# A change to a kernel

A Trainium2 kernel in Tile. Each change is traced through the code before it is run; then its result is given, and at the end why.

## The inputs

From the reference program:

~~~python
kernel_name = 'mk_decoder_preln_d1_seqx_r4_e13d2f'
~~~

The reference program's inputs, by name, type and shape:

~~~text
x: float32 [32, 256, 256]
ctx_1024: float32 [32, 77, 256]
mask_Bx1xSxS2_bk0: bool [32, 1, 256, 77]
L0_attn_Wq: float32 [256, 128]
L0_attn_Wk: float32 [256, 128]
L0_attn_Wv: float32 [256, 256]
L0_attn_Ws: float32 [256, 256]
L0_attn_Wg: float32 [256, 256]
L0_attn_Wo: float32 [256, 256]
L0_attn_qconv_w: float32 [128, 1, 4]
L0_attn_kconv_w: float32 [128, 1, 4]
L0_attn_vconv_w: float32 [256, 1, 4]
L0_attn_gnorm_w: float32 [64]
L0_xattn_W_q: float32 [256, 256]
L0_xattn_W_k: float32 [256, 256]
L0_xattn_W_v: float32 [256, 256]
L0_xattn_W_proj: float32 [256, 256]
L0_xattn_b_proj: float32 [256]
L0_ffn_gate_w: float32 [256, 8]
L0_ffn_Wu: float32 [8, 256, 64]
L0_ffn_Wv: float32 [8, 256, 64]
L0_ffn_Wo: float32 [8, 64, 256]
~~~

## The kernel

This version passes the check below. Parts that the changes do not touch are left out, as marked.

~~~python
import heapq
from collections import defaultdict
from contextlib import ExitStack
import concourse.bass as bass
import concourse.tile as tile
from concourse import mybir
from concourse.bass import ts
from concourse._compat import with_exitstack
F32 = mybir.dt.float32
U8 = mybir.dt.uint8
AF = mybir.ActivationFunctionType
ALU = mybir.AluOpType
AX = mybir.AxisListType
PSUM = bass.MemoryType.PSUM
P = 128
EPS = 1e-5
NEG = -1e10
H, HK, HV, M = 4, 32, 64, 64
ROPE_BASE = 10000.0
XH, XD = 16, 16
QH, NQ = 4, 4
NB, KB = 3, 103
KR = 112
NE, R = 8, 64
C_ID = 0
C_MASK = C_ID + P
C_COS = C_MASK + 3 * P
C_SIN = C_COS + 256
C_BLK = C_SIN + 256
C_REV = C_BLK + QH
C_END = C_REV + NE
PE, DVE, ACT, POOL, SP = "PE", "DVE", "ACT", "POOL", "SP"
RANK_SELF, RANK_CROSS, RANK_EXPERTS = 0.0, -1.0, 3.0
HOP = {PE: 150.0, DVE: 40.0, ACT: 40.0, POOL: 80.0, SP: 60.0}
TAIL = {PE: 170.0, DVE: 80.0, ACT: 105.0, POOL: 40.0}
ISSUE, LANDING = 500.0, 2500.0
def rows128(count, columns):
    return 10 + count * max(2 * columns, 260) / 2.4
def turns(count):
    return count * 109.0
def dve(columns, each=1.17):
    return each * columns
def act(columns, pointer=False):
    return 75 + 0.82 * columns + (80 if pointer else 0)
def pool(columns, each=1.78):
    return 80 + each * columns
CAUSAL, APPLY, AV = 850.0, 800.0, 1000.0
EACH = 190.0
class Event:
    time = None
class Buffer:
    def __init__(self, flow, tag, slot, uses):
        self.flow, self.tag, self.slot, self.uses, self.until = flow, tag, slot, uses, 0.0
        self.tile = None
    def drop(self, at=None):
        self.until = max(self.until, self.flow.finish if at is None else at)
        self.uses -= 1
        if not self.uses:
            self.flow.give(self)
class Take:
    def __init__(self, tag, uses=1):
        self.tag, self.uses = tag, uses
class Flow:
    def __init__(self, slots):
        self.slots = {tag: [(0.0, i) for i in range(n)] for tag, n in slots.items()}
        self.banks = [0.0] * slots["bank"]
        self.free = defaultdict(float)
        self.busy = defaultdict(float)
        self.threads = []
        self.finish = 0.0
        self.count = 0
    def start(self, rank, part):
        self.count += 1
        thread = [rank, self.count, self.finish, part, None, None]
        thread[4] = next(part)
        self.threads.append(thread)
        self.threads.sort(key=lambda t: t[:2])
    def event(self):
        return Event()
    def set(self, event, at=None):
        event.time = self.finish if at is None else at
    def resume(self, thread, value=None):
        self.finish = thread[2]
        try:
            thread[4] = thread[3].send(value)
        except StopIteration:
            self.threads.remove(thread)
    def give(self, buffer):
        if buffer.tag == "bank":
            self.banks[buffer.slot] = buffer.until
        elif buffer.tag == "bank2":
            self.banks[2 * buffer.slot] = self.banks[2 * buffer.slot + 1] = buffer.until
        else:
            heapq.heappush(self.slots[buffer.tag], (buffer.until, buffer.slot))
    def bank(self, tag, hold=False):
        banks = self.banks
        if tag == "bank":
# ... lines 98 to 114 left out
    def settle(self):
        moved = True
        while moved:
            moved = False
            for thread in list(self.threads):
# ... lines 120 to 124 left out
                elif isinstance(wish, Take) and self.slots[wish.tag]:
# ... lines 126 to 128 left out
                    moved = True
    def run(self):
        while True:
            self.settle()
            if not self.threads:
                return
            best = None
            for thread in self.threads:
                if isinstance(thread[4], tuple):
                    engine = thread[4][0]
                    hop = 0.0 if engine == thread[5] else HOP[engine]
                    begin = max(thread[2] + hop, self.free[engine])
                    if len(thread[4]) > 2:
                        got = self.bank(thread[4][2])
                        if not got:
                            continue
                        begin = max(begin, got[0] + HOP[engine])
                    if best is None or begin < best[0]:
                        best = begin, thread
            assert best, "every thread waits"
            begin, thread = best
            engine, ns = thread[4][:2]
            self.free[engine] = begin + ns
            self.busy[engine] += ns
            thread[2] = begin + ns + TAIL.get(engine, 0.0)
            thread[5] = engine
            if engine == SP:
                landing = Event()
                landing.time = begin + ns + LANDING
                self.resume(thread, landing)
            elif len(thread[4]) > 2:
                tag = thread[4][2]
                self.resume(thread, Buffer(self, tag, self.bank(tag, True)[1], 1))
            else:
                self.resume(thread)
@with_exitstack
def decoder_layer(
# ... lines 166 to 181 left out
    xwkT,
    xwvT,
    xwpT,
    bproj,
    gate_w,
    ewu,
    ewv,
    ewo,
    consts,
    out,
):
    nc = tc.nc
    B, T, D = x.shape
    S2 = ctxT.shape[2]
    ND = D // P
    NTT = T // P
    assert (T, D) == (256, 256) and B % 2 == 0
    const = ctx.enter_context(tc.tile_pool(name="const", bufs=1))
    work = ctx.enter_context(tc.tile_pool(name="work", bufs=1))
    small = ctx.enter_context(tc.tile_pool(name="small", bufs=6))
    dram = ctx.enter_context(
        tc.tile_pool(name="dram", bufs=2, space=bass.MemoryType.DRAM)
    )
    psum = ctx.enter_context(tc.tile_pool(name="psum", bufs=1, space=PSUM))
    TOK = [P, NTT, D]
    FEA = [P, ND, T]
    shapes = {
        "bank": (8, [P, 512]), "bank2": (0, [P, 2, 512]), "f": (35, TOK),
        "x": (8, TOK), "cx": (3, [P, ND, S2]), "mk": (3, [P, NTT, S2], U8),
        "h": TOK, "hT_a": FEA, "hT_x": FEA, "hT_e": (1, [P, ND, 2 * T]),
        "y": FEA, "th": FEA, "y2": FEA, "rp": FEA, "qk": FEA,
        "v": TOK, "E": TOK, "ET": FEA, "Rz": FEA, "cp": (4, [P, 2, 3 * P]),
        "okT": FEA, "ok": [P, NTT * H, M], "WT": FEA, "gate": [P, NTT * H, HV],
        "QT": FEA, "Kb": (2, [P, ND, QH, S2]), "V": (1, [S2, NQ, QH * XD]), "Vb": (2, [KR, NQ, NB, QH * XD]),
        "cap": (2, [P, NTT, S2]), "s": (3, [P, XH * S2 + 1]), "eT": (4, [KB, NB, NTT, P]),
        "ao": FEA,
        "esT": (1, [P, NE * R // P, 2 * T]), "wB": (1, [P, 2, 2 * T]), "e_th": [P, 2 * T],
    }
    flow = Flow({tag: s[0] for tag, s in shapes.items() if isinstance(s, tuple)})
    pairs = [psum.tile([P, 2, 512], F32, name=f"pair{i}", bufs=1) for i in range(4)]
    def take(tag, uses=1, name=None):
        shape = shapes[tag]
        kind = tag if isinstance(shape, tuple) else "f"
        buf = yield Take(kind, uses)
        dtype = F32
        if kind == tag:
            dtype = shape[2] if len(shape) > 2 else F32
            shape = shape[1]
        buf.tile = work.tile(
            shape, dtype, tag=f"{kind}{buf.slot}", name=name or tag, bufs=1
        )
        return buf
    def fill(tag, ns):
        buf = yield PE, ns, tag
        buf.tile = pairs[buf.slot] if tag == "bank2" else pairs[buf.slot // 2][:, buf.slot % 2, :]
        return buf
    def more(buf, ns):
        if buf is None:
            return (yield from fill("bank", ns))
        yield PE, ns
        return buf
    cst = const.tile([P, C_END], F32, name="cst")
    ident = cst[:, C_ID : C_ID + P]
    tri = cst[:, C_MASK : C_MASK + P]
    ones = cst[:, C_MASK + P : C_MASK + 2 * P]
    cos = cst[:, C_COS : C_COS + T]
    sin = cst[:, C_SIN : C_SIN + T]
    blk4 = cst[:, C_BLK : C_BLK + QH]
    rev = cst[:, C_REV : C_REV + NE]
    xs, kept = {}, {}
    loaded = [flow.event() for _ in range(B)]
    given = [flow.event() for _ in range(B)]
    attended = [flow.event() for _ in range(B)]
    crossed = [flow.event() for _ in range(B)]
    def fetch_x(n):
        buf = yield from take("x", name="xs")
        yield SP, ISSUE
        xs[n] = buf
        nc.sync.dma_start(out=buf.tile, in_=x[n].rearrange("(t p) d -> p t d", p=P))
        flow.set(loaded[n], flow.finish + 2 * LANDING)
    def fetch_all():
        for n in range(1, B):
            yield from fetch_x(n)
    def fetch_context(n):
        if n >= 3:
            yield attended[n - 3]
        cx = yield from take("cx", 2)
        mk = yield from take("mk")
        yield SP, 2 * ISSUE
        nc.sync.dma_start(out=cx.tile, in_=ctxT[n].rearrange("(c p) k -> p c k", p=P))
        nc.sync.dma_start(out=mk.tile, in_=mask[n, 0].rearrange("(t p) k -> p t k", p=P))
        kept[n] = cx, mk
        flow.set(given[n], flow.finish + LANDING)
    flow.start(0, fetch_x(0))
    flow.run()
    nc.sync.dma_start(out=cst, in_=consts)
    def weight(w, name):
        t = const.tile([P, w.shape[0] // P, w.shape[1]], F32, name=name)
        nc.sync.dma_start(out=t, in_=w.rearrange("(c p) n -> p c n", p=P))
        return t
    wq_s, wk_s = weight(wq, "wq_s"), weight(wk, "wk_s")
    conv = const.tile([P, 4, 4], F32, name="conv")
    nc.sync.dma_start(out=conv[:, 0, :], in_=qconv.rearrange("p o k -> p (o k)"))
    nc.sync.dma_start(out=conv[:, 1, :], in_=kconv.rearrange("p o k -> p (o k)"))
    nc.sync.dma_start(
        out=conv[:, 2:4, :], in_=vconv.rearrange("(c p) o k -> p c (o k)", p=P)
    )
    ws_s, wv_s = weight(ws, "ws_s"), weight(wv, "wv_s")
    wg_s, wo_s = weight(wg, "wg_s"), weight(wo, "wo_s")
    gn = const.tile([P, 1], F32, name="gn")
    for i in range(P // HV):
        nc.sync.dma_start(
            out=gn[i * HV : (i + 1) * HV, :], in_=gnorm.rearrange("(v o) -> v o", o=1)
        )
    xq_s, xk_s = weight(xwqT, "xq_s"), weight(xwkT, "xk_s")
    xv_s, xp_s = weight(xwvT, "xv_s"), weight(xwpT, "xp_s")
    bp = const.tile([P, D], F32, name="bp")
    nc.sync.dma_start(
        out=bp, in_=bproj.rearrange("(o d) -> o d", o=1).to_broadcast([P, D])
    )
    gate_s = weight(gate_w, "gate_s")
    eu_s = const.tile([P, ND, NE, R], F32, name="eu_s")
    ev_s = const.tile([P, ND, NE, R], F32, name="ev_s")
    for c in range(ND):
        nc.sync.dma_start(out=eu_s[:, c], in_=ewu[:, ts(c, P), :].rearrange("e p r -> p e r"))
        nc.sync.dma_start(out=ev_s[:, c], in_=ewv[:, ts(c, P), :].rearrange("e p r -> p e r"))
    NEC = NE * R // P
    eo_s = const.tile([P, NEC, D], F32, name="eo_s")
    nc.sync.dma_start(
        out=eo_s, in_=ewo.rearrange("e r d -> (e r) d").rearrange("(c p) d -> p c d", p=P)
    )
    mhalf = const.tile([P, NTT * H], F32, name="mhalf")
    nc.vector.memset(mhalf, -0.5)
    nc.vector.tensor_scalar(wo_s, wo_s, gn, 0.5, ALU.mult, ALU.mult)
    def halves(ps):
        return ps.rearrange("p (t n) -> p t n", t=2)
    def rsqrt(var, n, scale):
        t = small.tile([P, n], F32, tag=f"rs_t{n}", name="rs_t")
        r = small.tile([P, n], F32, tag=f"rs_r{n}", name="rs_r")
        yield DVE, 80
        nc.vector.tensor_scalar(t, var, scale, EPS, ALU.mult, ALU.add)
        yield POOL, 400 + 155 * n
        nc.gpsimd.tensor_tensor(r, t, mhalf[:, :n], ALU.pow)
        return r
    def turn_to(src, tag, done):
        ps = yield from fill("bank", turns(4))
        pv = halves(ps.tile)
        for c in range(ND):
            for t in range(2):
                nc.tensor.transpose(pv[:, c, ts(t, P)], src[:, t, ts(c, P)], ident)
        done.drop()
        return ps, pv
    def layernorm_T(xt, hT):
        st = small.tile([P, NTT, 6], F32, tag="ln_st", name="ln_st")
        mv = small.tile([P, NTT, 2], F32, tag="ln_mv", name="ln_mv")
        for t in range(NTT):
            yield DVE, 530
            nc.vector.bn_stats(st[:, t, :], xt[:, t, :])
            nc.vector.bn_aggr(mv[:, t, :], st[:, t, :])
        rstd = yield from rsqrt(mv[:, :, 1], NTT, 1.0)
        off = small.tile([P, NTT], F32, tag="ln_off", name="ln_off")
        yield DVE, 80
        nc.vector.scalar_tensor_tensor(off, mv[:, :, 0], -1.0, rstd, ALU.mult, ALU.mult)
        h = yield from take("h", name="ln_h")
        for t in range(NTT):
            yield ACT, act(D) + 160
            nc.scalar.activation(
                h.tile[:, t, :], xt[:, t, :], AF.Identity, bias=off[:, t : t + 1],
                scale=rstd[:, t : t + 1],
            )
        ps, pv = yield from turn_to(h.tile, "hT_ps", h)
        yield ACT, act(512)
        nc.scalar.copy(hT, pv)
        ps.drop()
    def project_T(hT, w, c, ps):
        for d in range(ND):
            nc.tensor.matmul(
                ps, lhsT=w[:, d, ts(c, P)], rhs=hT[:, d, :],
                start=(d == 0), stop=(d == ND - 1),
            )
    def project(hT, w, pv):
        n = w.shape[1]
        for t in range(NTT):
            for d in range(n):
                nc.tensor.matmul(
                    pv[:, t, :], lhsT=hT[:, d, ts(t, P)], rhs=w[:, d, :],
                    start=(d == 0), stop=(d == n - 1),
                )
    def causal_products(lhs, rhs, rows):
        ps = yield from fill("bank2", CAUSAL)
        for first, last, i0, t0 in ((0, 2 * P, 0, 0), (2 * P, 3 * P, P, P)):
# ... lines 373 to 379 left out
        nc.scalar.copy(a.tile[:, :, P : 2 * P], ps.tile[:, :, P : 2 * P])
        yield DVE, dve(4 * P)
        ends = [
            t[:, :, : 3 * P].rearrange("p u (a n) -> p u a n", n=P)[:, :, ::2]
            for t in (a.tile, ps.tile)
        ]
        nc.vector.tensor_tensor(
            ends[0], ends[1], tri.unsqueeze(1).unsqueeze(1).to_broadcast([P, 2, 2, P]), ALU.mult,
        )
        ps.drop()
        return a
    def causal_apply_T(a, v, c, pv):
        for i, first, last, t0 in ((0, 0, 2 * P, 0), (1, 2 * P, 3 * P, P)):
            for u in range(2):
                h = 2 * c + u
                nc.tensor.matmul(
                    pv[64 * u : 64 * u + 64, c, t0:], lhsT=v[:, i, h * M : (h + 1) * M],
                    rhs=a[:, u, first:last], start=(i == 0), stop=(i == 1),
                )
    def self_attention(n):
        rank = RANK_SELF + n
        yield loaded[n]
        xt = xs[n].tile
        hT = yield from take("hT_a", 4)
        yield from layernorm_T(xt, hT.tile)
        ready = [flow.event() for _ in range(2)]
        prods = [None, None]
        normed, valued, gated = flow.event(), flow.event(), flow.event()
        slots, values, gate = {}, {}, {}
        def conv_silu2(ws_, ks, name):
            ps = None
            for u, (w, c) in enumerate(ws_):
                ps = yield from more(ps, rows128(4, T))
                px = halves(ps.tile)
                project_T(hT.tile, w, c, px[:, u, :])
            hT.drop()
            y = yield from take("y")
            for u in range(2):
                yield ACT, act(T, True)
                nc.scalar.activation(
                    y.tile[:, u], px[:, u], AF.Copy, scale=conv[:, ks[u], 3:4]
                )
                for s in range(1, 4):
                    yield DVE, dve(T, 1.5)
                    nc.vector.scalar_tensor_tensor(
                        y.tile[:, u, s:], px[:, u, : T - s],
                        conv[:, ks[u], 3 - s : 4 - s], y.tile[:, u, s:], ALU.mult, ALU.add,
                    )
            ps.drop()
            th = yield from take("th")
            yield ACT, act(512)
            nc.scalar.activation(th.tile, y.tile, AF.Tanh, scale=0.5)
            y2 = yield from take("y2", name=name)
            yield DVE, dve(512)
            nc.vector.scalar_tensor_tensor(y2.tile, th.tile, 1.0, y.tile, ALU.add, ALU.mult)
            th.drop()
            y.drop()
            return y2
        SWAP = [(i + HK // 2) % HK for i in range(HK)]
        def queries_keys():
            y2 = yield from conv_silu2(((wq_s, 0), (wk_s, 0)), (0, 1), "cv_qk")
            y2.uses = 2
            yr = yield from take("rp")
            yield DVE, dve(512)
            nc.vector.stream_shuffle(yr.tile, y2.tile, SWAP)
            y2.drop()
            qk = yield from take("qk")
            yield POOL, pool(512, 2.3)
            nc.gpsimd.tensor_tensor(
                qk.tile, y2.tile, cos.unsqueeze(1).to_broadcast(FEA), ALU.mult
            )
            y2.drop()
            yield DVE, dve(512)
            nc.vector.tensor_tensor(
                yr.tile, yr.tile, sin.unsqueeze(1).to_broadcast(FEA), ALU.mult
            )
            yield POOL, pool(512, 2.3)
            nc.gpsimd.tensor_tensor(qk.tile, qk.tile, yr.tile, ALU.add)
            yr.drop()
            for c in range(2):
                rows = [slice(i * HK, (i + 1) * HK) for i in (2 * c, 2 * c + 1)]
                prods[c] = yield from causal_products(qk.tile[:, 1, :], qk.tile[:, 0, :], rows)
                flow.set(ready[c])
            qk.drop()
        def value():
            y2 = yield from conv_silu2(((wv_s, 0), (wv_s, 1)), (2, 3), "cv_v")
            ps = yield from fill("bank", turns(4))
            pv = halves(ps.tile)
            for t in range(NTT):
                for c in range(ND):
                    nc.tensor.transpose(pv[:, t, ts(c, P)], y2.tile[:, c, ts(t, P)], ident)
            y2.drop()
            values["v"] = v = yield from take("v")
            yield ACT, act(512)
            nc.scalar.activation(v.tile, pv, AF.Copy, scale=0.5)
            ps.drop()
            flow.set(valued)
        def slot_weights():
            ps = yield from fill("bank", rows128(8, 256))
            pv = halves(ps.tile)
            project(hT.tile, ws_s, pv)
            hT.drop()
            slots["E"] = E = yield from take("E", 2)
            yield DVE, dve(512)
            nc.vector.tensor_scalar(E.tile, pv, -32.0, 32.0, ALU.max, ALU.min)
            ps.drop()
            yield ACT, act(512)
            nc.scalar.activation(E.tile, E.tile, AF.Exp)
            ps, pv = yield from turn_to(E.tile, "ET_ps", E)
            slots["ET"] = ET = yield from take("ET")
            yield ACT, act(512)
            nc.scalar.copy(ET.tile, pv)
            ps.drop()
            slots["Rz"] = Rz = yield from take("Rz", name="RzT")
            for c in range(ND):
                yield DVE, 800
                nc.vector.tensor_tensor_scan(
                    Rz.tile[:, c, :], ones[:, :1].to_broadcast([P, T]), ET.tile[:, c, :],
                    0.0, ALU.mult, ALU.add,
                )
            for c in range(ND):
                yield DVE, dve(T, 6.5)
                nc.vector.reciprocal(Rz.tile[:, c, :], Rz.tile[:, c, :])
            flow.set(normed)
        def output_gate():
            ps = yield from fill("bank", rows128(8, 256))
            project(hT.tile, wg_s, halves(ps.tile))
            hT.drop()
            pv = ps.tile.rearrange("p (a v) -> p a v", v=HV)
            gate["g"] = g = yield from take("gate")
            yield ACT, act(512)
            nc.scalar.activation(g.tile, pv, AF.Tanh, scale=0.5)
            yield DVE, dve(512)
            nc.vector.scalar_tensor_tensor(g.tile, g.tile, 1.0, pv, ALU.add, ALU.mult)
            ps.drop()
            flow.set(gated)
        flow.start(rank, slot_weights())
        flow.start(rank, queries_keys())
        flow.start(rank + 0.1, value())
        flow.start(rank + 0.2, output_gate())
        yield ready[0]
        ps = None
        for c in range(ND):
            yield ready[c]
            ps = yield from more(ps, APPLY)
# ... lines 525 to 541 left out
        mx = small.tile([P, NTT * H], F32, tag="ok_mx", name="ok_mx")
        sm = small.tile([P, NTT * H], F32, tag="ok_sm", name="ok_sm")
        rs = small.tile([P, NTT * H], F32, tag="ok_rs", name="ok_rs")
# ... lines 545 to 562 left out
        WT = yield from take("WT")
# ... lines 564 to 567 left out
        rows = [slice(i * M, (i + 1) * M) for i in range(2)]
# ... lines 569 to 585 left out
        ps, pv = yield from turn_to(ovT.tile, "o_ps", ovT)
        po = ps.tile.rearrange("p (a v) -> p a v", v=HV)
        sq = yield from take("rp", name="sq")
        sqv = sq.tile.rearrange("p t (h v) -> p (t h) v", v=HV)
        ss = small.tile([P, NTT * H], F32, tag="o_ss", name="o_ss")
        for i in range(NTT * H):
            yield ACT, EACH + 0.84 * HV
            nc.scalar.activation(
                sqv[:, i, :], po[:, i, :], AF.Square, accum_out=ss[:, i : i + 1]
# ... lines 595 to 597 left out
        ob = yield from take("ok", name="o")
        yield DVE, dve(512)
        nc.vector.tensor_tensor(ob.tile, po, gate["g"].tile, ALU.mult)
        ps.drop()
        gate["g"].drop()
        rstd = yield from rsqrt(ss, NTT * H, 1.0 / HV)
        yield POOL, pool(512)
        nc.gpsimd.tensor_tensor(
            ob.tile, ob.tile, rstd.unsqueeze(2).to_broadcast([P, NTT * H, HV]), ALU.mult
        )
        ps, pv = yield from turn_to(
            ob.tile.rearrange("p (t h) v -> p t (h v)", t=NTT), "oT_ps", ob
        )
        oT = yield from take("WT", name="oT")
        yield ACT, act(512)
        nc.scalar.copy(oT.tile, pv)
        ps.drop()
        ps = yield from fill("bank", rows128(8, 256))
        project(oT.tile, wo_s, halves(ps.tile))
        oT.drop()
        yield DVE, dve(512)
        nc.vector.tensor_tensor(xt, halves(ps.tile), xt, ALU.add)
        ps.drop()
        flow.set(attended[n])
    starts = [KB * i for i in range(NB)]
    WIDE = NB * KB
    assert WIDE == QH * S2 + 1
    spread_v = [
        dram.tile([-(-(NQ * WIDE + KR - KB) * QH * XD // P) * P], F32, name=f"spread_v{i}", bufs=1)
        for i in range(2)
    ]
    def clear():
        n = spread_v[0].shape[0] // P
        buf = yield from take("cp", name="zeros")
        zeros = buf.tile.rearrange("p u n -> p (u n)")[:, :n]
        yield POOL, pool(n)
        nc.gpsimd.memset(zeros, 0.0)
        landed = yield SP, 2 * ISSUE
        for d in spread_v:
            nc.sync.dma_start(out=d.rearrange("(p n) -> p n", p=P), in_=zeros)
        buf.drop(landed.time)
    def diagonal(d):
        step = S2 * QH * XD + XD
        return d[: NQ * QH * step].rearrange("(h s) -> h s", s=step)[
            :, : S2 * QH * XD
        ].rearrange("h (k n) -> k h n", n=QH * XD)[:, :, :XD]
    def blocks(d):
        n = QH * XD
        return bass.AP(
            tensor=d.tensor, offset=d.offset, ap=[[n, KR], [KB * n, NQ * NB], [1, n]]
        )
    def cross_attention(n):
        rank = RANK_CROSS + n
        turned_in, keyed, capped = flow.event(), flow.event(), flow.event()
        made = {}
        def context():
            yield given[n]
            cx, mk = kept.pop(n)
            ps = yield from fill("bank", rows128(8, S2))
            pk = ps.tile[:, : ND * S2].rearrange("p (c k) -> p c k", c=ND)
            for c in range(ND):
                project_T(cx.tile, xk_s, c, pk[:, c, :])
            cx.drop()
            made["K"] = Kb = yield from take("Kb")
            yield DVE, dve(616)
            nc.vector.tensor_tensor(
                Kb.tile,
                pk.unsqueeze(2).to_broadcast([P, ND, QH, S2]),
                blk4.unsqueeze(1).unsqueeze(3).to_broadcast([P, ND, QH, S2]),
                ALU.mult,
            )
            ps.drop()
            flow.set(keyed)
            made["cap"] = cap = yield from take("cap")
            yield DVE, 150
            nc.vector.tensor_scalar(
                cap.tile, mk.tile, 3e38, NEG, ALU.mult, ALU.add
            )
            mk.drop()
            flow.set(capped)
            ps = yield from fill("bank", rows128(4, 256))
            for d in range(ND):
                nc.tensor.matmul(
                    ps.tile[:S2, :D], lhsT=cx.tile[:, d, :], rhs=xv_s[:, d, :],
                    start=(d == 0), stop=(d == ND - 1),
                )
            cx.drop()
            V = yield from take("V")
            yield ACT, act(256)
            nc.scalar.copy(V.tile.rearrange("k q n -> k (q n)"), ps.tile[:S2, :D])
            ps.drop()
            d = spread_v[n % 2]
            landed = yield SP, ISSUE
            nc.sync.dma_start(
                out=diagonal(d), in_=V.tile.rearrange("k q (h n) -> k (q h) n", n=XD)
            )
            V.drop(landed.time)
            yield landed
            made["V"] = Vb = yield from take("Vb")
            landed = yield SP, ISSUE
            nc.sync.dma_start(
                out=Vb.tile.rearrange("k q i n -> k (q i) n"),
                in_=blocks(d),
            )
            flow.set(turned_in, landed.time)
        yield attended[n]
        flow.start(rank, context())
        xt = xs[n].tile
        hT = yield from take("hT_x")
        yield from layernorm_T(xt, hT.tile)
        ps = None
        for c in range(ND):
            ps = yield from more(ps, rows128(4, 256))
            pq = halves(ps.tile)
            project_T(hT.tile, xq_s, c, pq[:, c, :])
        hT.drop()
        QT = yield from take("QT", NTT)
# ... lines 715 to 720 left out
        Kb.uses = cap.uses = NTT
        s, weighted = [None] * NTT, [flow.event() for _ in range(NTT)]
        def weights(t):
            s[t] = buf = yield from take("s", NQ)
            sv = buf.tile[:, : XH * S2].rearrange("p (h k) -> p h k", k=S2)
            yield POOL, 60
            nc.gpsimd.memset(buf.tile[:, XH * S2 :], 0.0)
            for c in range(ND):
                ps = yield from fill("bank2", 620)
                for u in range(2):
                    half = slice(64 * u, 64 * u + 64)
                    nc.tensor.matmul(
                        ps.tile[:, u, : QH * S2], lhsT=QT.tile[half, c, ts(t, P)],
                        rhs=Kb.tile[half, c].rearrange("p h k -> p (h k)"),
                        start=True, stop=True,
                    )
                yield DVE, dve(2 * QH * S2)
                nc.vector.tensor_tensor(
                    sv[:, 8 * c : 8 * c + 8, :].rearrange("p (q h) k -> p q h k", q=2),
                    ps.tile[:, :, : QH * S2].rearrange("p q (h k) -> p q h k", k=S2),
                    cap.tile[:, t, :].unsqueeze(1).unsqueeze(1).to_broadcast([P, 2, QH, S2]),
                    ALU.min,
                )
                ps.drop()
            QT.drop()
            Kb.drop()
            cap.drop()
            mx = small.tile([P, XH], F32, tag="s_mx", name="s_mx")
            sm = small.tile([P, XH], F32, tag="s_sm", name="s_sm")
            rs = small.tile([P, XH], F32, tag="s_rs", name="s_rs")
            yield DVE, dve(XH * S2, 1.09)
            nc.vector.tensor_reduce(mx, sv, AX.X, ALU.max, negate=True)
            for h in range(XH):
                yield ACT, EACH + 0.84 * S2
                nc.scalar.activation(
                    sv[:, h, :], sv[:, h, :], AF.Exp, bias=mx[:, h : h + 1],
                    accum_out=sm[:, h : h + 1],
                )
            yield DVE, 150
            nc.vector.reciprocal(rs, sm)
            yield POOL, pool(XH * S2, 1.73)
            nc.gpsimd.tensor_tensor(
                sv, sv, rs.unsqueeze(2).to_broadcast([P, XH, S2]), ALU.mult
            )
            flow.set(weighted[t])
        for t in range(NTT):
            flow.start(rank + 0.1 * t, weights(t))
        yield POOL, pool(512, 2.2)
        nc.gpsimd.tensor_tensor(xt, xt, bp.unsqueeze(1).to_broadcast(TOK), ALU.add)
        for t in range(NTT):
            yield weighted[t]
        e = []
        for q in range(NQ):
            ps = yield from fill("bank2", turns(NB * NTT))
            flat = ps.tile.rearrange("p a n -> p (a n)")[:KB, : NB * NTT * P]
            pe = flat.rearrange("k (i t q) -> k i t q", i=NB, t=NTT)
            for i in range(NB):
                for t in range(NTT):
                    first = q * QH * S2 + starts[i]
                    nc.tensor.transpose(pe[:, i, t, :], s[t].tile[:, first : first + KB], ident)
            for t in range(NTT):
                s[t].drop()
# ... lines 783 to 789 left out
        ps = None
        for c in range(ND):
            ps = yield from more(ps, AV)
            pa = halves(ps.tile)
# ... lines 794 to 808 left out
        ps.drop()
        ps = yield from fill("bank", rows128(8, 256))
        project(ao.tile, xp_s, halves(ps.tile))
        ao.drop()
        yield DVE, dve(512)
        nc.vector.tensor_tensor(xt, halves(ps.tile), xt, ALU.add)
        ps.drop()
        flow.set(crossed[n])
    J = 2 * NTT
    def experts(n):
        rank = RANK_EXPERTS + n
        hT = yield from take("hT_e")
        for b in range(2):
            yield crossed[n + b]
            yield from layernorm_T(xs[n + b].tile, hT.tile[:, :, b * T : (b + 1) * T])
        def row(tag, k=NE):
            return small.tile([P, J, k], F32, tag=tag, name=tag, bufs=2)
        def wide(a):
            return a.to_broadcast([P, J, NE])
        ps = yield from fill("bank", rows128(4 * J, NE))
        pl = ps.tile[:, : J * NE].rearrange("p (j e) -> p j e", e=NE)
        for j in range(J):
            for d in range(ND):
                nc.tensor.matmul(
                    pl[:, j, :], lhsT=hT.tile[:, d, ts(j, P)], rhs=gate_s[:, d, :],
                    start=(d == 0), stop=(d == ND - 1),
                )
        lg = row("lg")
        yield ACT, act(J * NE)
        nc.scalar.copy(lg, pl)
        ps.drop()
        revb = rev.unsqueeze(1).to_broadcast([P, J, NE])
        def top(l, k):
            m = row(f"tp_m{k}", 1)
            hot = row(f"tp_h{k}")
            first = row(f"tp_f{k}", 1)
            yield DVE, 130
            nc.vector.tensor_reduce(m, l, AX.X, ALU.max)
            yield DVE, 130
            nc.vector.tensor_tensor(hot, l, wide(m), ALU.is_equal)
# ... lines 849 to 884 left out
        wd = dram.tile([NE, 2 * T], F32, tag="wd", name="wd")
        landed = yield SP, ISSUE
# ... lines 887 to 892 left out
        def spread_weights(c):
            wB[c] = wB[c + 1] = buf = yield from take("wB", 2)
            yield spread
            landed = yield SP, 2 * ISSUE
            n = P // R
            for i in range(n):
                nc.sync.dma_start(
                    out=buf.tile[i * R : (i + 1) * R],
                    in_=wd.rearrange("(c i) t -> i c t", i=n)[i, c : c + 2]
                    .unsqueeze(0).to_broadcast([R, 2, 2 * T]),
                )
            flow.set(there[c], landed.time)
            flow.set(there[c + 1], landed.time)
        def chunk(c, done):
            pu = yield from fill("bank", rows128(4, 512))
            project_T(hT.tile, eu_s.rearrange("p d e r -> p d (e r)"), c, pu.tile)
            th = yield from take("e_th")
            yield ACT, act(512)
            nc.scalar.activation(th.tile, pu.tile, AF.Tanh, scale=0.5)
            yield DVE, dve(512)
            nc.vector.scalar_tensor_tensor(th.tile, th.tile, 1.0, pu.tile, ALU.add, ALU.mult)
            pu.drop()
            pv = yield from fill("bank", rows128(4, 512))
            project_T(hT.tile, ev_s.rearrange("p d e r -> p d (e r)"), c, pv.tile)
            hT.drop()
            yield DVE, dve(512)
            nc.vector.tensor_tensor(th.tile, th.tile, pv.tile, ALU.mult)
            pv.drop()
            yield there[c]
            yield POOL, pool(512, 2.3)
            nc.gpsimd.tensor_tensor(sT.tile[:, c, :], th.tile, wB[c].tile[:, c % 2], ALU.mult)
            th.drop()
            wB[c].drop()
            flow.set(done)
        done = [flow.event() for _ in range(NEC)]
        wB, there = {}, [flow.event() for _ in range(NEC)]
        for c in range(0, NEC, 2):
            flow.start(rank, spread_weights(c))
        for c in range(NEC):
            flow.start(rank + 0.01 * c, chunk(c, done[c]))
        for c in range(NEC):
            yield done[c]
        sT.uses = 2
        for b in range(2):
            ps = None
            for t in range(NTT):
                ps = yield from more(ps, rows128(2 * NEC, 256))
                for d in range(NEC):
                    nc.tensor.matmul(
                        halves(ps.tile)[:, t, :], lhsT=sT.tile[:, d, ts(NTT * b + t, P)],
                        rhs=eo_s[:, d, :], start=(d == 0), stop=(d == NEC - 1),
                    )
            sT.drop()
            xt = xs[n + b].tile
            yield DVE, dve(512)
            nc.vector.tensor_tensor(xt, halves(ps.tile), xt, ALU.add)
            ps.drop()
            landed = yield SP, ISSUE
            nc.sync.dma_start(out=out[n + b].rearrange("(t p) d -> p t d", p=P), in_=xt)
            xs[n + b].drop(landed.time)
    def attentions(first):
        for n in range(first, B, 3):
            yield from self_attention(n)
    def crossings(first):
        for n in range(first, B, 2):
            yield from fetch_context(n)
            yield from cross_attention(n)
    def all_experts():
        for n in range(0, B, 2):
            yield from experts(n)
    with tc.manual_schedule():
        flow.start(0, clear())
        flow.start(0, fetch_all())
        for i in range(3):
            flow.start(0, attentions(i))
        for i in range(2):
            flow.start(0, crossings(i))
        flow.start(0, all_experts())
        flow.run()
def _constants():
    import numpy as np
    c = np.zeros((P, C_END), np.float32)
    p = np.arange(P)
    c[:, C_ID : C_ID + P] = np.eye(P)
    tri = (p[None, :] >= p[:, None]).astype(np.float32)
    c[:, C_MASK : C_MASK + 3 * P] = np.concatenate([tri, np.ones((P, P), np.float32), tri], 1)
    half = HK // 2
    f32 = np.float32
    inv = f32(1.0) / f32(ROPE_BASE) ** (np.arange(0, HK, 2, dtype=f32) / f32(HK))
    ang = (np.arange(256, dtype=f32)[None, :] * inv[p % half][:, None]).astype(f32)
    c[:, C_COS : C_COS + 256] = np.cos(ang)
    c[:, C_SIN : C_SIN + 256] = np.where(p % HK < half, -1, 1)[:, None] * np.sin(ang)
    c[p, C_BLK + p % 64 // XD] = 1.0
    c[:, C_REV : C_REV + NE] = NE - np.arange(NE)
    return c
_IN = [
    "x", "ctx_1024", "mask_Bx1xSxS2_bk0",
# ... lines 990 to 994 left out
_TRANSPOSED = {
    "ctx_1024", "L0_xattn_W_q", "L0_xattn_W_k", "L0_xattn_W_v", "L0_xattn_W_proj",
}
def kernel(**inputs):
# ... lines 999 to 1003 left out
    def given(name, a):
        a = np.ascontiguousarray(a)
        arrays[name] = a
        args.append(
            nc.dram_tensor(name, a.shape, mybir.dt.from_np(a.dtype), kind="ExternalInput").ap()
        )
# ... lines 1010 to 1015 left out
    shape = np.asarray(inputs["x"]).shape
    args.append(nc.dram_tensor("out_0_dram", shape, F32, kind="ExternalOutput").ap())
# ... lines 1018 to 1022 left out
~~~

## The check

Each version is built for the chip and then run in the instruction-level simulator with its race detector on. The run must end, and the outputs must be finite and agree with the reference within bounds. A version can fail by a data race, a semaphore race, a deadlock, NaN or inf, wrong values, a read of memory that it has not written, or a refusal by the build. The simulator fills memory that was never written with NaN and refuses most reads of bytes that still belong to an earlier tile. Tile gives a tile its slot at its first write; tiles of one tag take their slots in the order in which the code first writes them, while other ready work may be reordered; a deadlock over slots is found when the kernel is built. The race detector takes semaphore waits and drains, with what follows from them, as order. Queue order serves between TensorE's matmuls and transposes, except in the row-tile case below; on another engine it does not order a compute instruction's write after an earlier compute instruction's read, whatever the distance. It also counts as data races, when nothing orders them, two engines on one PSUM bank and 32-partition quadrant, reads included; two matmuls from different row tiles of one tiling mode into one bank and quadrant; and two Pool instructions in which different Q7 cores both read or both write the same 16 partitions, the cores being counted from each operand's start partition. A wait on an engine's compute instruction covers its earlier compute instructions. Most reads of SBUF or PSUM bytes last written under another tensor's name are refused, padding included.

## Change 1, to the kernel above

~~~diff
--- before.py
+++ after.py
@@ -1,4 +1,5 @@
 import heapq
+import math
 from collections import defaultdict
 from contextlib import ExitStack
 import concourse.bass as bass
@@ -33,7 +34,8 @@
 RANK_SELF, RANK_CROSS, RANK_EXPERTS = 0.0, -1.0, 3.0
 HOP = {PE: 150.0, DVE: 40.0, ACT: 40.0, POOL: 80.0, SP: 60.0}
 TAIL = {PE: 170.0, DVE: 80.0, ACT: 105.0, POOL: 40.0}
-ISSUE, LANDING = 500.0, 2500.0
+ISSUE, LANDING, WIRE = 500.0, 2500.0, 200.0
+ATTENTIONS, CROSSINGS = 4, 2
 def rows128(count, columns):
     return 10 + count * max(2 * columns, 260) / 2.4
 def turns(count):
@@ -206,8 +208,8 @@
     TOK = [P, NTT, D]
     FEA = [P, ND, T]
     shapes = {
-        "bank": (8, [P, 512]), "bank2": (0, [P, 2, 512]), "f": (35, TOK),
-        "x": (8, TOK), "cx": (3, [P, ND, S2]), "mk": (3, [P, NTT, S2], U8),
+        "bank": (8, [P, 512]), "bank2": (0, [P, 2, 512]), "f": (28, TOK),
+        "x": (10, TOK), "cx": (3, [P, ND, S2]), "mk": (3, [P, NTT, S2], U8),
         "h": TOK, "hT_a": FEA, "hT_x": FEA, "hT_e": (1, [P, ND, 2 * T]),
         "y": FEA, "th": FEA, "y2": FEA, "rp": FEA, "qk": FEA,
         "v": TOK, "E": TOK, "ET": FEA, "Rz": FEA, "cp": (4, [P, 2, 3 * P]),
@@ -253,15 +255,16 @@
     given = [flow.event() for _ in range(B)]
     attended = [flow.event() for _ in range(B)]
     crossed = [flow.event() for _ in range(B)]
+    wire = [0.0]
+    def arrival(nbytes):
+        wire[0] = max(wire[0], flow.finish) + nbytes / WIRE
+        return wire[0] + LANDING
     def fetch_x(n):
         buf = yield from take("x", name="xs")
         yield SP, ISSUE
         xs[n] = buf
         nc.sync.dma_start(out=buf.tile, in_=x[n].rearrange("(t p) d -> p t d", p=P))
-        flow.set(loaded[n], flow.finish + 2 * LANDING)
-    def fetch_all():
-        for n in range(1, B):
-            yield from fetch_x(n)
+        flow.set(loaded[n], arrival(4 * P * NTT * D))
     def fetch_context(n):
         if n >= 3:
             yield attended[n - 3]
@@ -271,48 +274,88 @@
         nc.sync.dma_start(out=cx.tile, in_=ctxT[n].rearrange("(c p) k -> p c k", p=P))
         nc.sync.dma_start(out=mk.tile, in_=mask[n, 0].rearrange("(t p) k -> p t k", p=P))
         kept[n] = cx, mk
-        flow.set(given[n], flow.finish + LANDING)
-    flow.start(0, fetch_x(0))
-    flow.run()
-    nc.sync.dma_start(out=cst, in_=consts)
-    def weight(w, name):
+        flow.set(given[n], arrival(4 * P * ND * S2))
+    def rows(w, name):
         t = const.tile([P, w.shape[0] // P, w.shape[1]], F32, name=name)
-        nc.sync.dma_start(out=t, in_=w.rearrange("(c p) n -> p c n", p=P))
-        return t
-    wq_s, wk_s = weight(wq, "wq_s"), weight(wk, "wk_s")
+        return t, w.rearrange("(c p) n -> p c n", p=P)
+    wq_s, wq = rows(wq, "wq_s")
+    wk_s, wk = rows(wk, "wk_s")
+    ws_s, ws = rows(ws, "ws_s")
+    wv_s, wv = rows(wv, "wv_s")
+    wg_s, wg = rows(wg, "wg_s")
+    wo_s, wo = rows(wo, "wo_s")
+    xq_s, xwqT = rows(xwqT, "xq_s")
+    xk_s, xwkT = rows(xwkT, "xk_s")
+    xv_s, xwvT = rows(xwvT, "xv_s")
+    xp_s, xwpT = rows(xwpT, "xp_s")
+    gate_s, gate_w = rows(gate_w, "gate_s")
     conv = const.tile([P, 4, 4], F32, name="conv")
-    nc.sync.dma_start(out=conv[:, 0, :], in_=qconv.rearrange("p o k -> p (o k)"))
-    nc.sync.dma_start(out=conv[:, 1, :], in_=kconv.rearrange("p o k -> p (o k)"))
-    nc.sync.dma_start(
-        out=conv[:, 2:4, :], in_=vconv.rearrange("(c p) o k -> p c (o k)", p=P)
-    )
-    ws_s, wv_s = weight(ws, "ws_s"), weight(wv, "wv_s")
-    wg_s, wo_s = weight(wg, "wg_s"), weight(wo, "wo_s")
     gn = const.tile([P, 1], F32, name="gn")
-    for i in range(P // HV):
-        nc.sync.dma_start(
-            out=gn[i * HV : (i + 1) * HV, :], in_=gnorm.rearrange("(v o) -> v o", o=1)
-        )
-    xq_s, xk_s = weight(xwqT, "xq_s"), weight(xwkT, "xk_s")
-    xv_s, xp_s = weight(xwvT, "xv_s"), weight(xwpT, "xp_s")
     bp = const.tile([P, D], F32, name="bp")
-    nc.sync.dma_start(
-        out=bp, in_=bproj.rearrange("(o d) -> o d", o=1).to_broadcast([P, D])
-    )
-    gate_s = weight(gate_w, "gate_s")
+    mhalf = const.tile([P, NTT * H], F32, name="mhalf")
+    NEC = NE * R // P
     eu_s = const.tile([P, ND, NE, R], F32, name="eu_s")
     ev_s = const.tile([P, ND, NE, R], F32, name="ev_s")
-    for c in range(ND):
-        nc.sync.dma_start(out=eu_s[:, c], in_=ewu[:, ts(c, P), :].rearrange("e p r -> p e r"))
-        nc.sync.dma_start(out=ev_s[:, c], in_=ewv[:, ts(c, P), :].rearrange("e p r -> p e r"))
-    NEC = NE * R // P
     eo_s = const.tile([P, NEC, D], F32, name="eo_s")
-    nc.sync.dma_start(
-        out=eo_s, in_=ewo.rearrange("e r d -> (e r) d").rearrange("(c p) d -> p c d", p=P)
-    )
-    mhalf = const.tile([P, NTT * H], F32, name="mhalf")
-    nc.vector.memset(mhalf, -0.5)
-    nc.vector.tensor_scalar(wo_s, wo_s, gn, 0.5, ALU.mult, ALU.mult)
+    names = "id s q k v conv table g xk xv o xq xp bp gate experts"
+    have = {name: flow.event() for name in names.split()}
+    def loads():
+        def load(name, *pairs, each=ISSUE):
+            n = 0
+            for to, source in pairs:
+                yield SP, each
+                nc.sync.dma_start(out=to, in_=source)
+                n += 4 * math.prod(to.shape)
+            flow.set(have[name], arrival(n))
+        nc.vector.memset(mhalf, -0.5)
+        yield from fetch_x(0)
+        yield from load("id", (ident, consts[:, C_ID : C_ID + P]))
+        yield from load("s", (ws_s, ws))
+        yield from load("q", (wq_s, wq))
+        yield from load("k", (wk_s, wk))
+        yield from load(
+            "conv",
+            (conv[:, 0, :], qconv.rearrange("p o k -> p (o k)")),
+            (conv[:, 1, :], kconv.rearrange("p o k -> p (o k)")),
+            (conv[:, 2:4, :], vconv.rearrange("(c p) o k -> p c (o k)", p=P)),
+        )
+        yield from load("table", (cst[:, C_MASK:], consts[:, C_MASK:]))
+        yield from fetch_x(1)
+        yield from load("v", (wv_s, wv))
+        yield from load("g", (wg_s, wg))
+        yield from fetch_x(2)
+        flow.start(0, crossings(0))
+        yield from load("xk", (xk_s, xwkT))
+        yield from load("xv", (xv_s, xwvT))
+        yield from load(
+            "o", (wo_s, wo),
+            *[(gn[i * HV : (i + 1) * HV, :], gnorm.rearrange("(v o) -> v o", o=1)) for i in range(P // HV)],
+        )
+        yield have["o"]
+        yield DVE, dve(512)
+        nc.vector.tensor_scalar(wo_s, wo_s, gn, 0.5, ALU.mult, ALU.mult)
+        yield from load("xq", (xq_s, xwqT))
+        yield from load("xp", (xp_s, xwpT))
+        yield from load(
+            "bp", (bp, bproj.rearrange("(o d) -> o d", o=1).to_broadcast([P, D]))
+        )
+        flow.start(0, clear())
+        for i in range(1, CROSSINGS):
+            flow.start(0, crossings(i))
+        for n in range(3, ATTENTIONS):
+            yield from fetch_x(n)
+        yield from load("gate", (gate_s, gate_w))
+        yield from load(
+            "experts",
+            *[
+                (to[:, c], source[:, ts(c, P), :].rearrange("e p r -> p e r"))
+                for c in range(ND) for to, source in ((eu_s, ewu), (ev_s, ewv))
+            ],
+            (eo_s, ewo.rearrange("e r d -> (e r) d").rearrange("(c p) d -> p c d", p=P)),
+            each=3 * ISSUE,
+        )
+        for n in range(max(3, ATTENTIONS), B):
+            yield from fetch_x(n)
     def halves(ps):
         return ps.rearrange("p (t n) -> p t n", t=2)
     def rsqrt(var, n, scale):
@@ -399,6 +442,7 @@
     def self_attention(n):
         rank = RANK_SELF + n
         yield loaded[n]
+        yield have["id"]
         xt = xs[n].tile
         hT = yield from take("hT_a", 4)
         yield from layernorm_T(xt, hT.tile)
@@ -407,6 +451,7 @@
         normed, valued, gated = flow.event(), flow.event(), flow.event()
         slots, values, gate = {}, {}, {}
         def conv_silu2(ws_, ks, name):
+            yield have["conv"]
             ps = None
             for u, (w, c) in enumerate(ws_):
                 ps = yield from more(ps, rows128(4, T))
@@ -437,7 +482,9 @@
             return y2
         SWAP = [(i + HK // 2) % HK for i in range(HK)]
         def queries_keys():
+            yield have["k"]
             y2 = yield from conv_silu2(((wq_s, 0), (wk_s, 0)), (0, 1), "cv_qk")
+            yield have["table"]
             y2.uses = 2
             yr = yield from take("rp")
             yield DVE, dve(512)
@@ -462,6 +509,7 @@
                 flow.set(ready[c])
             qk.drop()
         def value():
+            yield have["v"]
             y2 = yield from conv_silu2(((wv_s, 0), (wv_s, 1)), (2, 3), "cv_v")
             ps = yield from fill("bank", turns(4))
             pv = halves(ps.tile)
@@ -475,6 +523,7 @@
             ps.drop()
             flow.set(valued)
         def slot_weights():
+            yield have["s"]
             ps = yield from fill("bank", rows128(8, 256))
             pv = halves(ps.tile)
             project(hT.tile, ws_s, pv)
@@ -502,6 +551,7 @@
                 nc.vector.reciprocal(Rz.tile[:, c, :], Rz.tile[:, c, :])
             flow.set(normed)
         def output_gate():
+            yield have["g"]
             ps = yield from fill("bank", rows128(8, 256))
             project(hT.tile, wg_s, halves(ps.tile))
             hT.drop()
@@ -608,6 +658,7 @@
         ps, pv = yield from turn_to(
             ob.tile.rearrange("p (t h) v -> p t (h v)", t=NTT), "oT_ps", ob
         )
+        yield have["o"]
         oT = yield from take("WT", name="oT")
         yield ACT, act(512)
         nc.scalar.copy(oT.tile, pv)
@@ -652,6 +703,7 @@
         made = {}
         def context():
             yield given[n]
+            yield have["xv"]
             cx, mk = kept.pop(n)
             ps = yield from fill("bank", rows128(8, S2))
             pk = ps.tile[:, : ND * S2].rearrange("p (c k) -> p c k", c=ND)
@@ -700,8 +752,9 @@
                 in_=blocks(d),
             )
             flow.set(turned_in, landed.time)
+        flow.start(rank, context())
         yield attended[n]
-        flow.start(rank, context())
+        yield have["xq"]
         xt = xs[n].tile
         hT = yield from take("hT_x")
         yield from layernorm_T(xt, hT.tile)
@@ -763,6 +816,7 @@
                 sv, sv, rs.unsqueeze(2).to_broadcast([P, XH, S2]), ALU.mult
             )
             flow.set(weighted[t])
+        yield have["bp"]
         for t in range(NTT):
             flow.start(rank + 0.1 * t, weights(t))
         yield POOL, pool(512, 2.2)
@@ -821,6 +875,7 @@
         for b in range(2):
             yield crossed[n + b]
             yield from layernorm_T(xs[n + b].tile, hT.tile[:, :, b * T : (b + 1) * T])
+        yield have["gate"]
         def row(tag, k=NE):
             return small.tile([P, J, k], F32, tag=tag, name=tag, bufs=2)
         def wide(a):
@@ -928,6 +983,7 @@
         wB, there = {}, [flow.event() for _ in range(NEC)]
         for c in range(0, NEC, 2):
             flow.start(rank, spread_weights(c))
+        yield have["experts"]
         for c in range(NEC):
             flow.start(rank + 0.01 * c, chunk(c, done[c]))
         for c in range(NEC):
@@ -951,22 +1007,19 @@
             nc.sync.dma_start(out=out[n + b].rearrange("(t p) d -> p t d", p=P), in_=xt)
             xs[n + b].drop(landed.time)
     def attentions(first):
-        for n in range(first, B, 3):
+        for n in range(first, B, ATTENTIONS):
             yield from self_attention(n)
     def crossings(first):
-        for n in range(first, B, 2):
+        for n in range(first, B, CROSSINGS):
             yield from fetch_context(n)
             yield from cross_attention(n)
     def all_experts():
         for n in range(0, B, 2):
             yield from experts(n)
     with tc.manual_schedule():
-        flow.start(0, clear())
-        flow.start(0, fetch_all())
-        for i in range(3):
+        flow.start(0, loads())
+        for i in range(ATTENTIONS):
             flow.start(0, attentions(i))
-        for i in range(2):
-            flow.start(0, crossings(i))
         flow.start(0, all_experts())
         flow.run()
 def _constants():
~~~

### Trace

1. Hunks in order.
   - `import math`; new `WIRE`, `ATTENTIONS`, `CROSSINGS`.
   - Tags: `f` 35 to 28 slots, `x` 8 to 10.
   - `arrival` models load times; `fetch_all` is removed.
   - The straight-line constant loads become the thread `loads()`, with one event in `have` per group. `clear()` and `crossings(...)` are started from inside it.
   - `yield have[...]` lines go into attention, context, cross attention and experts.
   - `context()` is started before `yield attended[n]`.
   - Strides 3 and 2 become `ATTENTIONS` = 4 and `CROSSINGS` = 2; the start block is shortened.

2. Space. `f` loses 7 slots and `x` gains 2, each slot 2x256x4 = 2048 bytes per partition, so SBUF shrinks by 10 KiB. No new tile appears.

3. Legality of new operands. `consts[:, C_MASK:]` into `cst[:, C_MASK:]` has 908 columns on both sides. The `gn` loads, `bp` broadcast and `memset(mhalf, -0.5)` are the old instructions moved. The `memset` stands before the first yield of `loads()`, so it is emitted before any `rsqrt`. Nothing illegal here.

4. Which constants are read, and is each load emitted first? Emission follows the model's clock: `run` takes the thread with the smallest `begin`, a tie going to the earlier one in a list sorted by rank, then count. SP times: `fetch_x(0)` 60-560, `id` to 1060, `s` to 1560, `q` to 2060, `k` to 2560, `conv` (three) to 4060, `table` to 4560, x1 5060, `v` 5560, `g` 6060, x2 6560.

5. Suspicion: `slot_weights` waits only on `have["s"]` but reads `ones`, part of `table`. The wire model gives x0 560+1311 = 1871, `id` 2198, `s` 3509, so the event is at 6009. `table` is emitted with begin 4060, and the scan comes after matmuls, an Exp and transposes. Written first; closed. `q` precedes `k` in one thread, so waiting for `k` covers both; `xk` before `xv` likewise.

6. Suspicion: a `project(oT.tile, wo_s, ...)` before the scaling by `gn`. Wire continues: `q` 4164, `k` 4820, `conv` 4861, `table` 7185, x1 8496, `v` 9807, `g` 11117, x2 12428, `xk` 13739, `xv` 15050, `o` 16363. So `have["o"]` is 18863, and the DVE scaling is wished at 18903 with rank 0 and the lowest count of that rank. Attention 0 has its keys at 7320 and values at 12307. Before `oT` it has convolutions, two 1258 ns Pool steps, causal products, the second softmax and a 1640 ns `pow`, so it arrives several microseconds after 18.9. Closed on the printed costs.

7. Removed order: `clear()` used to be started first, and `context()` only after `attended[n]`. Who writes the bytes that `context()` reads? `diagonal(d)` writes only `[:, :, :XD]`, 16 columns of each 64-wide row (at a stride of `step`). `blocks(d)` reads full 64-wide rows, `KR` = 112 of them in each of 12 blocks. Every other element is written only by `clear()`: `out=d.rearrange("(p n) -> p n", p=P), in_=zeros`. So `clear`'s DMA must be emitted before `context(0)` writes and reads `spread_v[0]`. No event joins the two threads; only the clock can order them.

8. When does `context(0)` reach SP? `crossings(0)` starts at 6560, but `loads` (lower count, equal rank) wins each SP tie through `xk` 7060, `xv` 7560 and `o` 9060. Then `fetch_context(0)` holds SP 9060-10060, and `arrival` gives 16363+394 = 16757, so `given[0]` = 19257. `have["xv"]` is 17550, earlier.
   From 19257: PE 19407 + 877 + 170; DVE 20494 + 721 + 80; DVE 150 + 80 gives 21525; PE 21675 + 863 + 170; ACT 22748 + 285 + 105; SP wished at 23198 if nothing contends.

9. When does `clear` reach SP? `loads` passes the DVE scaling at about 19582, then `xq`, `xp`, `bp` on SP from 19642 to 21142. There it runs `flow.start(0, clear())`. Pool: 623 columns cost 1189, so SP is wished at 21142+80+1189+40+60 = 22511. Taken alone, that would be 690 ns ahead of the context.

10. Correction to step 9: that wish does not win SP. From 21142 `loads` issues without a wait: x3 to 21642, `gate` to 22142, then the five `experts` transfers at `each=3 * ISSUE` = 1500. SP has no `TAIL`, so the next `begin` of `loads` equals `free[SP]`. The `begin` of `clear` is also `free[SP]`, and `if best is None or begin < best[0]` keeps the earlier list entry. `loads` has rank 0 and a lower count, so `clear` loses every tie. Without interruptions the experts run to 29642, and `fetch_x(4)` onwards follows while `x` slots last. If scaling is late, this whole chain moves later together, so `clear` is still at least about 8500 ns after its own start.

11. Does `context(0)` lose the ties too? Its rank is `RANK_CROSS + 0` = -1.0, so it sorts before `loads` and wins. The first experts transfer holds SP 22142-23642. At 23642 the context takes SP and emits the V diagonal write; landing is 24142+2500 = 26642. `loads` takes 24142-25642 and 25642-27142. At 27142 the context wins again and emits the `blocks(d)` read into `Vb`. Two experts transfers are still ahead of `clear`.

12. Could contention delay the context enough? Rank -1 wins each tie on PE, DVE and ACT too, so each step loses at most the remainder of one running instruction: about 1000 on PE twice, 1664 on DVE twice, 500 on ACT. The worst sum puts the SP wish near 29.0 us, still before 29.64, and all of these at once is unlikely. The inside of `bank` is left out, so a bank wait is not counted. `V`, `Vb`, `Kb` and `cap` have their own tags, free for the first trip; the `cp` slot of `clear` can only delay `clear` further.

13. Consequence. Tile orders accesses by the code's emission, so the block read depends on the diagonal write and the later zero write waits for the read. No race follows. The read takes the off-diagonal bytes of a DRAM tile that nothing has written, filled with NaN by the simulator. `Vb` then holds NaN in the other heads' columns and the padding rows. The Trainium skill's TensorE page describes the array as accumulating every streamed product over K, so a NaN among the stationary or moving values is not masked by a zero. The AV lines are left out, but those columns exist to be added as zeros. The NaN passes through `project` with `xp_s` into `xt` and `out[0]`.

14. Remaining places, briefly. `bp`, `xq`, `gate` and `experts` are each waited for before use; `xp_s` is emitted before `bp`, which cross attention waits for. With `ATTENTIONS` = 4, x3 is fetched without need of a freed slot, and ten `x` slots cover the batches in flight.

15. Weighing. The one fault is `clear()` starved on SP behind `loads`, while `context(0)`, by its rank, writes and reads `spread_v[0]` first. The source memory was never written, and the simulator fills such memory with NaN, so the expected first sign is NaN on the way to the output. A plain report of an unwritten read is the second possibility.

Verdict before the run: it produces NaN or inf (chance of passing: 10 in 100).

### Result

The version produced NaN or inf.

~~~text
NonfiniteError: spread_v0_92 has 64720 nan elements, 75.24181547619048%
~~~

## Trying a fix

Steps 7 to 13 found this fault: `clear()` is emitted after `context(0)`. The message's 86016 elements (64720 / 0.7524) are the 112 x 12 x 64 of `blocks(d)`. The 21296 finite ones are 16 x (16 x 77 diagonal rows + 11 x 9 repeated), so no zero was there. The zeros must be emitted first.

~~~diff
--- before.py
+++ after.py
@@ -325,4 +325,5 @@
         yield from load("g", (wg_s, wg))
         yield from fetch_x(2)
+        yield from clear()
         flow.start(0, crossings(0))
         yield from load("xk", (xk_s, xwkT))
@@ -340,5 +341,4 @@
             "bp", (bp, bproj.rearrange("(o d) -> o d", o=1).to_broadcast([P, D]))
         )
-        flow.start(0, clear())
         for i in range(1, CROSSINGS):
             flow.start(0, crossings(i))
~~~

`loads` now runs `clear()` to its end before any `crossings` thread exists, so both zero writes precede every context by construction, and Tile orders the accesses. The `cp` slot is free around 6560, and SP moves by about 2600, hidden behind the modelled wire at 12428. No space is added. The remaining risk is a fault that the NaN hid, such as an ordering among the four attentions, or a slot deadlock after the small shift. Chance of passing: 87 in 100.

The patched version passed the check.

The pass confirms that the zero fill now precedes every read; the patched version was not run on a chip. The patch cures the fault. It leaves at least two orders to the modelled clock. `have["o"]` is set before the DVE scaling of `wo_s`; an event after the scaling would close that. `slot_weights` waits for `have["s"]` but reads `ones`, which the later `table` load writes; a wait for `have["table"]` before the scan would close that. The pass does not prove either order for other costs.

## Why change 1 failed

The rule comes from the code and the check: an element of a DRAM tile that a plain DMA reads as float32 needs a writer before that read. Tile orders accesses as the code emits them, so a fill emitted after the read cannot serve it. The earlier kernel was protected because it started `clear()` first and `context()` only after `yield attended[n]`. By the code, a chip would be harmed too: `Vb` would take whatever HBM held as off-diagonal values (not run).

The trace in hindsight. The forecast was right. Step 7 decided it, with steps 10 and 11 supplying the SP ties. One number is false: step 12 takes a running PE instruction as about 1000, but `rows128(8, 256)`, as in `slot_weights` and `output_gate`, is 1717. With it the worst sum is near 30.5 us, past 29.64, so that bound did not close the question; the failing run did. The recount gives the same 23198 for the context's SP wish, 22511 for that of `clear`, 29642 for the experts and 27142 for the block read. Step 12 also treats only the first SP wish, not the later block read, and leaves `bank` uncounted, which it says. Step 6 estimates the attention's arrival across left-out lines; the patched version keeps that order by the clock and passed. Step 13 infers the AV use from lines left out; the message stops earlier, at the `spread_v` read.

To carry over. When a change moves a one-time write, such as a zero fill, or its reader into separate threads ordered only by a modelled clock, look for an event or a start order that joins them. If there is none, work out rank, count and ties on the shared queue.
